# Projection stage: layer-norm row scaling moved from GpSimd to the Vector engine, with statistics and scaling reordered within the Vector step

A Trainium2 kernel in raw Bass, reviewed for correctness before it was run.

## The reference

~~~python
import numpy as np
import jax
import jax.numpy as jnp
def _softmax(x, axis=-1):
    return jax.nn.softmax(x, axis=axis)
def _gelu(x):
    return jax.nn.gelu(x, approximate=True)
def _silu(x):
    return jax.nn.silu(x)
def _sigmoid(x):
    return jax.nn.sigmoid(x)
def _layernorm(x, axis=-1, eps=1e-05):
    m = jnp.mean(x, axis=axis, keepdims=True)
    v = jnp.var(x, axis=axis, keepdims=True)
    return (x - m) / jnp.sqrt(v + eps)
def _scatter_add(tgt, idx, src, axis=0):
    return tgt.at[idx].add(src)
def _segment_sum(src, seg, n):
    return jax.ops.segment_sum(src, seg, n)
kernel_name = 'mk_seq_preln_d1_jaxref_r8_cdaf72'
def setup_inputs(seed: int=0):
    np.random.seed(seed)
    _w = jnp.asarray
    def _L0_attn_setup():
        import jax, jax.numpy as jnp
        import numpy as np
        E = 128
        H = 16
        HD = E // H
        MAX_REL = 20
        key = jax.random.key(seed)
        ks = jax.random.split(key, 12)
        B, S = (4, 128)
        def lin_w(k):
            return jax.random.normal(k, (E, E), dtype=jnp.float32) * (1.0 / np.sqrt(E))
        return {'hidden_states': jax.random.normal(ks[0], (B, S, E), dtype=jnp.float32), 'Wq': lin_w(ks[1]), 'bq': jnp.zeros((E,), jnp.float32), 'Wk': lin_w(ks[2]), 'bk': jnp.zeros((E,), jnp.float32), 'Wv': lin_w(ks[3]), 'bv': jnp.zeros((E,), jnp.float32), 'Wo': lin_w(ks[4]), 'bo': jnp.zeros((E,), jnp.float32), 'rel_k': jax.random.uniform(ks[5], (2 * MAX_REL + 1, HD), jnp.float32, -0.24, 0.24), 'rel_v': jax.random.uniform(ks[6], (2 * MAX_REL + 1, HD), jnp.float32, -0.24, 0.24)}
    _L0_attn_in = _L0_attn_setup()
    def _L0_ffn_setup():
        import jax, jax.numpy as jnp
        import numpy as np
        DIM = 128
        HIDDEN = 384
        SCALE = 1.0 / 127.0
        def _dequant(w_int, dtype):
            return w_int.astype(dtype) * jnp.asarray(SCALE, dtype)
        key = jax.random.key(seed)
        k_x, k_g, k_u, k_d = jax.random.split(key, 4)
        x = jax.random.normal(k_x, (4, 256, DIM), dtype=jnp.float32)
        w_gate = jax.random.randint(k_g, (HIDDEN, DIM), -127, 128, dtype=jnp.int32)
        w_up = jax.random.randint(k_u, (HIDDEN, DIM), -127, 128, dtype=jnp.int32)
        w_down = jax.random.randint(k_d, (DIM, HIDDEN), -127, 128, dtype=jnp.int32)
        return {'x': x, 'w_gate': w_gate, 'w_up': w_up, 'w_down': w_down}
    _L0_ffn_in = _L0_ffn_setup()
    _d = {'L0_attn_hidden_states': _L0_attn_in['hidden_states'], 'L0_attn_Wq': _L0_attn_in['Wq'], 'L0_attn_bq': _L0_attn_in['bq'], 'L0_attn_Wk': _L0_attn_in['Wk'], 'L0_attn_bk': _L0_attn_in['bk'], 'L0_attn_Wv': _L0_attn_in['Wv'], 'L0_attn_bv': _L0_attn_in['bv'], 'L0_attn_Wo': _L0_attn_in['Wo'], 'L0_attn_bo': _L0_attn_in['bo'], 'L0_attn_rel_k': _L0_attn_in['rel_k'], 'L0_attn_rel_v': _L0_attn_in['rel_v'], 'L0_ffn_w_gate': _L0_ffn_in['w_gate'], 'L0_ffn_w_up': _L0_ffn_in['w_up'], 'L0_ffn_w_down': _L0_ffn_in['w_down']}
    _x0 = _d['L0_attn_hidden_states']
    _d['L0_attn_hidden_states'] = jax.random.normal(jax.random.fold_in(jax.random.key(seed), 1), (16, 512, 128), dtype=_x0.dtype)
    del _x0
    return _d
def reference(L0_attn_hidden_states, L0_attn_Wq, L0_attn_bq, L0_attn_Wk, L0_attn_bk, L0_attn_Wv, L0_attn_bv, L0_attn_Wo, L0_attn_bo, L0_attn_rel_k, L0_attn_rel_v, L0_ffn_w_gate, L0_ffn_w_up, L0_ffn_w_down):
    def _L0_attn_ref(hidden_states, Wq, bq, Wk, bk, Wv, bv, Wo, bo, rel_k, rel_v):
        import jax, jax.numpy as jnp
        import numpy as np
        E = 128
        H = 16
        HD = E // H
        MAX_REL = 20
        B, S, _ = hidden_states.shape
        scale = jnp.sqrt(jnp.float32(HD))
        def proj(W, b):
            return (hidden_states @ W.T + b).reshape(B, S, H, HD).transpose(0, 2, 1, 3)
        q = proj(Wq, bq)
        k = proj(Wk, bk)
        v = proj(Wv, bv)
        pos = jnp.arange(S)
        idx = jnp.clip(pos[None, :] - pos[:, None], -MAX_REL, MAX_REL) + MAX_REL
        rk2 = rel_k[idx]
        rv2 = rel_v[idx]
        attn1 = jnp.einsum('bhqd,bhkd->bhqk', q, k)
        attn2 = jnp.einsum('bhqd,qkd->bhqk', q, rk2)
        attn = jax.nn.softmax((attn1 + attn2) / scale, axis=-1)
        w1 = jnp.einsum('bhqk,bhkd->bhqd', attn, v)
        w2 = jnp.einsum('bhqk,qkd->bhqd', attn, rv2)
        x = (w1 + w2).transpose(0, 2, 1, 3).reshape(B, S, E)
        out = x @ Wo.T + bo
        return out
    def _L0_ffn_ref(x, w_gate, w_up, w_down):
        import jax, jax.numpy as jnp
        import numpy as np
        DIM = 128
        HIDDEN = 384
        SCALE = 1.0 / 127.0
        def _dequant(w_int, dtype):
            return w_int.astype(dtype) * jnp.asarray(SCALE, dtype)
        wg = _dequant(w_gate, x.dtype)
        wu = _dequant(w_up, x.dtype)
        wd = _dequant(w_down, x.dtype)
        gate = jnp.einsum('bsd,hd->bsh', x, wg)
        up = jnp.einsum('bsd,hd->bsh', x, wu)
        h = jax.nn.silu(gate) * up
        return jnp.einsum('bsh,dh->bsd', h, wd)
    x = L0_attn_hidden_states
    x = x + _L0_attn_ref(_layernorm(x, axis=-1), L0_attn_Wq, L0_attn_bq, L0_attn_Wk, L0_attn_bk, L0_attn_Wv, L0_attn_bv, L0_attn_Wo, L0_attn_bo, L0_attn_rel_k, L0_attn_rel_v)
    x = x + _L0_ffn_ref(_layernorm(x, axis=-1), L0_ffn_w_gate, L0_ffn_w_up, L0_ffn_w_down)
    return x
_drawn_inputs = setup_inputs
def setup_inputs(seed=0):
    import zlib
    import numpy as np
    out = dict(_drawn_inputs(seed))
    spreads = {'L0_attn_bq': (0.0, 0.53),
     'L0_attn_bk': (0.0, 0.8),
     'L0_attn_bv': (0.0, 0.1),
     'L0_attn_bo': (0.0, 0.1)}
    factors = {'L0_attn_rel_k': 2.784}
    for name, (base, spread) in spreads.items():
        noise = np.random.default_rng([zlib.crc32(name.encode()), seed]).standard_normal(out[name].shape)
        drawn = base * np.exp(spread * noise) if base else spread * noise
        out[name] = jnp.asarray(drawn.astype(out[name].dtype))
    for name, factor in factors.items():
        out[name] = (out[name] * factor).astype(out[name].dtype)
    return out
~~~

## The kernel before

This version passed the check below.

Parts that the change does not touch are left out, as marked.

~~~python
from contextlib import ExitStack
import numpy as np
import concourse.bass as bass
from concourse import mybir
F32 = mybir.dt.float32
BF16 = mybir.dt.bfloat16
I32 = mybir.dt.int32
ALU = mybir.AluOpType
ACT = mybir.ActivationFunctionType
AX_X, AX_XY = mybir.AxisListType.X, mybir.AxisListType.XY
ONES_BF16 = float(np.array([0x3F803F80], np.uint32).view(np.float32)[0])
P = 128
B, S, E = 16, 512, 128
H, HD = 16, 8
REL = 20
NREL = 2 * REL + 1
T = S // P
U = B * T
F = 384
FC = F // P
EPS = 1e-5
SLOTS = 6
K_SLOT = {0: (0, 3, 5), 1: (1, 4), 2: (2,)}
Q_SLOT = {0: (0, 1, 2), 1: (3, 4), 2: (5,)}
PARTS = 3
OPR = SLOTS * HD
GROW = 96
DROW = GROW + 3
ROWS = DROW + 3
HG = 8
NG = H // HG
SUB = T * NG
QB = 2
QROW = 64
QROWS = QROW * (QB - 1) + OPR
WB = 8
WR = P // (WB * HD)
CW = -(-REL // WB) * WB
# ... lines 39 to 41 left out
ZLO_W = ZLO_0 + P
ZHI_0 = -QB
ZHI_W = ZHI_0 + REL + P
EXT_0 = 176
EXT = 2 * EXT_0 + 1
VW = 2 * T * H * V16
VGW = VW + 4 * T * H
# ... lines 49 to 75 left out
class Memory:
    def __init__(self, nc, ctx):
        self.nc, self.ctx = nc, ctx
    def sb(self, name, shape, dt=F32):
        return self.ctx.enter_context(self.nc.sbuf_tensor(name, shape, dt))
    def ps(self, name, shape, dt=F32):
        return self.ctx.enter_context(self.nc.psum_tensor(name, shape, dt))
    def sem(self, name):
        return self.ctx.enter_context(self.nc.semaphore(name))
def setup_constants(nc, m, k, d):
    s_ld, s_id, s_z, s_vg, s_v = (m.sem("su_" + n) for n in ("loaded", "pool", "zero", "values", "vector"))
    ones = m.sb("su_ones", [P, P])
    wgi = m.sb("su_wgi", [P, F], I32)
# ... lines 89 to 119 left out
    with nc.Block() as block:
        @block.sync
        def _(sp):
            sp.wait_ge(s_z, 1)
            for dst, src in loads:
                sp.dma_start(dst, src).then_inc(s_ld, 16)
        @block.gpsimd
        def _(pool):
            n = 0
            def link(ins):
                nonlocal n
                n += 1
                ins.then_inc(s_id, 1)
                pool.wait_ge(s_id, n)
            link(nc.gpsimd.memset(ones[:, :], 1.0))
            link(nc.gpsimd.memset(k["ident"][:, :], 0.0))
            link(nc.gpsimd.affine_select(out=k["ident"][:, :], in_=k["ident"][:, :], compare_op=ALU.not_equal, fill=1.0,
                                         base=0, pattern=[[-1, P]], channel_multiplier=1))
            for b in range(WR):
                w = k["wmask"][b * WB * HD:(b + 1) * WB * HD, :]
                link(nc.gpsimd.affine_select(out=w, in_=ones[b * WB * HD:(b + 1) * WB * HD, 0:WB], compare_op=ALU.is_ge, fill=0.0,
                                             base=-HD * (WB - 1), pattern=[[HD, WB]], channel_multiplier=1))
                link(nc.gpsimd.affine_select(out=w, in_=w, compare_op=ALU.is_ge, fill=0.0,
                                             base=HD * WB - 1, pattern=[[-HD, WB]], channel_multiplier=-1))
            link(nc.gpsimd.memset(k["red"][:, :, :], 0.0))
            for p in range(2):
                nc.gpsimd.memset(k["q"][p][:, :, :], 0.0)
                nc.gpsimd.memset(k["qd"][p][:, :, :], 0.0)
                nc.gpsimd.memset(k["vg"][p][:, 0:VW], 0.0).then_inc(s_vg, 1)
        @block.scalar
        def _(act):
# ... lines 151 to 158 left out
        def _(dve):
# ... lines 160 to 165 left out
            for tile in (z, rkj, slot):
                ins = nc.vector.memset(tile[:, :], 0.0)
            ins.then_inc(s_z, 1)
            nc.vector.memset(k["k"][0][0:GROW, :, :], 0.0)
            nc.vector.memset(k["k"][0][GROW:P, :, :].rearrange("p h t -> p (h t)").bitcast(F32), ONES_BF16)
            dve.wait_ge(s_ld, 16 * len(loads))
            dve.wait_ge(s_id, 3 + 2 * WR + 1)
            link(nc.vector.tensor_scalar(z[:, 0:ZLO_W], z[:, 0:ZLO_W], rkj[:, 0:1], None, ALU.subtract))
            link(nc.vector.tensor_scalar(z[:, ZLO_W:], z[:, ZLO_W:], rkj[:, 1:2], None, ALU.subtract))
            for part in range(PARTS):
                link(nc.vector.tensor_copy(zp[:, :], z[:, :]))
                if part == 0:
                    link(nc.vector.tensor_scalar(k["z"][:, :], zp[:, :], slot[:, 0:1], None, ALU.mult))
                else:
                    link(nc.vector.scalar_tensor_tensor(out=k["z"][:, :], in0=zp[:, :], scalar=slot[:, part:part + 1],
                                                        in1=k["z"][:, :], op0=ALU.mult, op1=ALU.add))
                if part < PARTS - 1:
                    link(nc.vector.tensor_tensor(z[:, :], z[:, :], zp[:, :], ALU.subtract))
            for name, nq, side in (("tvd", P, 0), ("tvm", CW, 0), ("tvp", CW, 1)):
                v = k[name][:, :].rearrange("p (q d) -> p q d", d=HD)
                link(nc.vector.tensor_tensor(v, v, bc(rvb[:, side, :], 1, nq), ALU.subtract))
            link(nc.vector.tensor_tensor(k["bk0"][:, :], bkc[:, :], rkc[:, 0:1], ALU.add))
            for side in range(2):
                link(nc.vector.tensor_tensor(k["bv2"][:, side, :].rearrange("p (h d) -> p h d", d=HD),
                                             bvb[:, :].rearrange("p (h d) -> p h d", d=HD),
                                             bc(rvb[:, side, :], 1, H), ALU.add))
            link(nc.vector.tensor_reduce(hm[:, :], k["ident"][:, :].rearrange("p (d h) -> p h d", h=H), AX_X, ALU.add))
            link(nc.vector.tensor_scalar(rkd[:, :], rkc[:, :], rkc[:, 0:1], None, ALU.subtract))
            link(nc.vector.tensor_scalar(k["relend"][:, :], hm[:, :], rkd[:, NREL - 1:NREL], None, ALU.mult))
            for i in range(2):
                link(nc.vector.tensor_tensor(k["relbd"][:, i, :].rearrange("p (h r) -> p h r", h=H),
                                             bc(rkd[:, 1 + REL * i:1 + REL * (i + 1)], 1, H),
                                             bc(hm[:, :], 2, REL), ALU.mult))
            link(nc.vector.tensor_reduce(k["red"][:, :, 0:HD],
                                         k["ident"][:, :].rearrange("p (b j d) -> p b d j", b=WR, d=HD), AX_X, ALU.add))
            link(nc.vector.tensor_scalar(k["minus"][:, :], k["ident"][:, :], -1.0, None, ALU.mult))
            dve.wait_ge(s_vg, 2)
            for p in range(2):
                nc.vector.memset(k["vg"][p][:, 0:VW].rearrange("p (n c) -> p n c", c=V16)[:, :, HD:HD + 1], 1.0)
            link(nc.vector.memset(k["eps"][:, :], EPS))
            link(nc.vector.memset(k["root"][:, :], -0.5))
            link(nc.vector.memset(k["one"][:, :], 1.0))
def layernorm_statistics(nc, x, tmp, link, s_var):
    for t in range(T):
        ins = nc.vector.bn_stats(tmp["st"][:, t, :], x[:, t, :])
    link(ins)
    nc.vector.memset(tmp["gap"][:, :], 0.0)
    for t in range(T):
        ins = nc.vector.bn_aggr(tmp["mv"][:, t, :], tmp["st"][:, t, :])
    ins.then_inc(s_var, 1)
def inverse_deviation(nc, pool, k, tmp, at, s_var, s_eps, s_rstd):
    pool.wait_ge(s_var, at.count(1, 1))
    nc.gpsimd.tensor_tensor(tmp["std"][:, :], tmp["mv"][:, :, 1], k["eps"][:, 0:1].to_broadcast([P, T]), ALU.add).then_inc(s_eps, 1)
    pool.wait_ge(s_eps, at.count(1, 1))
    nc.gpsimd.tensor_tensor(tmp["rstd"][:, :], tmp["std"][:, :], k["root"][:, 0:1].to_broadcast([P, T]), ALU.pow).then_inc(s_rstd, 1)
def layernorm_rows(engine, x, xn, tmp):
    for t in range(T):
        ins = engine.tensor_scalar(xn[:, t, :], x[:, t, :], tmp["mv"][:, t, 0:1], tmp["rstd"][:, t:t + 1],
                                      ALU.subtract, ALU.mult)
    return ins
def load_score_operands(sp, k, d, batch, p):
    for name, dst, slots_of in (("kop", k["k"][p], K_SLOT), ("qop", k["q"][p], Q_SLOT)):
        for part, slots in slots_of.items():
            src = d[name][bass.ds(batch, 1), part].rearrange("o (d h) t -> (o d) h t", h=H)
            if name == "qop":
                sp.dma_start(dst[slots[0] * HD:(slots[-1] + 1) * HD, :, :], bc(src, 0, len(slots))).then_inc(k["kq_in"][p], 16)
            else:
                for n in slots:
                    sp.dma_start(dst[n * HD:(n + 1) * HD, :, :], src).then_inc(k["kq_in"][p], 16)
def stage_project(nc, m, k, d):
    X = [m.sb(f"a_x{p}", [P, T, E]) for p in range(2)]
    xn = m.sb("a_xn", [P, T, E])
    xnT = m.sb("a_xnT", [P, S])
    QF = [m.sb(f"a_qf{p}", [P, S]) for p in range(2)]
    PB = [m.sb(f"a_parts{p}", [P, 2, PARTS, S], BF16) for p in range(2)]
    VT = k["vg"]
    qr = m.sb("a_qr", [P, S])
    db, dr = m.sb("a_db", [P, 3, T * H], BF16), m.sb("a_dr", [P, T * H])
    gr, idle = m.sb("a_gr", [P, T, H]), m.sb("a_idle", [P, 1])
    tmp = {"st": m.sb("a_st", [P, T, 6]), "mv": m.sb("a_mv", [P, T, 2]), "std": m.sb("a_std", [P, T]),
           "rstd": m.sb("a_rstd", [P, T]), "gap": m.sb("a_gap", [P, 1])}
    pT, pq, pk, pv = (m.ps(f"a_p{n}", [P, S]) for n in "tqkv")
    pd = m.ps("a_pd", [P, T * H])
    pr = m.ps("a_pr", [P, 2, S])
    names = ("x_in0", "x_in1", "var", "eps", "rstd", "xn", "xT", "xTs", "proj", "qevac", "kevac", "kless", "kpart", "qsplit", "ksplit", "vevac",
             "ends", "dsplit", "rel", "relmax", "vdone", "out0", "out1", "dv", "stats", "pl")
    s = {n: m.sem("a_s_" + n) for n in names}
    x_in, out = ([s[f"{n}{p}"] for p in range(2)] for n in ("x_in", "out"))
    NLINK = 3
    NOUT = 2 + 1
    def at0(c):
        return At(0, c, 2, B)
    with nc.Block() as block:
        @block.sync
        def _(sp):
            def load_x(at):
                sp.dma_start(X[at.c % 2][:, :, :],
                             d["x"][bass.ds(at.count(), 1)].rearrange("o (t p) e -> p (o t) e", p=P)).then_inc(x_in[at.c % 2], 16)
            load_x(at0(0))
            load_x(at0(1))
            def step(at):
                p = at.c % 2
                if at.plus(2).exists():
                    sp.wait_ge(s["xn"], at.count(1, 1))
                    load_x(at.plus(2))
                if not at.plus(1).exists():
                    for b in range(2):
                        sp.wait_ge(out[b], 16 * NOUT * (B // 2 - 1))
                        load_score_operands(sp, k, d, b, b)
                dsts = [d[n][bass.ds(at.count(), 1)].rearrange("o s p t -> p (o s) t") for n in ("qop", "kop")]
                for n, ready in ((0, "qsplit"), (1, "ksplit")):
                    sp.wait_ge(s[ready], at.count(1, 1))
                    sp.dma_start(dsts[n], PB[p][:, n, :, :]).then_inc(out[p], 16)
                sp.wait_ge(s["vdone"], at.count(1, 1))
                sp.dma_start(d["vg"][bass.ds(at.count(), 1)].rearrange("o p t -> p (o t)"), VT[p][:, :]).then_inc(out[p], 16)
            run(sp, step, 2, B)
            for p in range(2):
                sp.wait_ge(out[p], 16 * NOUT * B // 2)
        @block.tensor
        def _(pe):
            def transposes(at):
                pe.wait_ge(s["xn"], at.count(1, 1))
                if at.since(1):
                    pe.wait_ge(s["xTs"], at.count())
                for t in range(T):
                    ins = nc.tensor.transpose(pT[:, t * P:(t + 1) * P], xn[:, t, :], k["ident"][:, :])
                ins.then_inc(s["xT"], 1)
            def project(at, n):
                if n == 0:
                    pe.wait_ge(s["xTs"], at.count(1, 1))
                    if at.since(1):
                        pe.wait_ge(s["qevac"], at.count())
                if n == 1 and at.since(1):
                    pe.wait_ge(s["ksplit"], at.count())
# ... lines 300 to 325 left out
                pe.wait_ge(s[("kevac", "kpart")[part]], at.count(1, 1))
                nc.tensor.matmul(pk[:, :], k["minus"][:, :], PB[at.c % 2][:, 1, part, :],
                                 start=False, stop=True, skip_group_check=True).then_inc(s["kless"], 1)
            transposes(at0(0))
            for n in range(3):
                project(at0(0), n)
            subtract_k_part(at0(0), 0)
            def step(at):
                after = at.plus(1)
                ends(at)
                relative_terms(at, 0)
                if after.exists():
                    transposes(after)
                subtract_k_part(at, 1)
                for t in range(1, T):
                    relative_terms(at, t)
                    if after.exists():
                        project(after, t - 1)
                if after.exists():
                    subtract_k_part(after, 0)
            run(pe, step, 2, B)
        @block.scalar
        def _(act):
            def rows(at):
                act.wait_ge(s["xT"], at.count(1, 1))
                if at.since(1):
                    act.wait_ge(s["proj"], at.count(3))
                nc.scalar.copy(xnT[:, :], pT[:, :]).then_inc(s["xTs"], 1)
            def part(at, n, part, bank):
                bias = k[("bq", "bk0")[n]][:, 0:1]
                return nc.scalar.activation(PB[at.c % 2][:, n, part, :], bank[:, :], ACT.Identity, bias=bias)
            def projected(at):
                act.wait_ge(s["proj"], at.count(3, 1))
                if at.since(2):
                    act.wait_ge(out[at.c % 2], at.even(1) * (16 * NOUT))
                part(at, 0, 0, pq)
                nc.scalar.activation(QF[at.c % 2][:, :], pq[:, :], ACT.Identity, bias=k["bq"][:, 0:1]).then_inc(s["qevac"], 1)
                act.wait_ge(s["proj"], at.count(3, 2))
                part(at, 1, 0, pk).then_inc(s["kevac"], 1)
                act.wait_ge(s["kless"], at.count(2, 1))
                part(at, 1, 1, pk).then_inc(s["kpart"], 1)
            rows(at0(0))
            projected(at0(0))
            def step(at):
                if at.plus(1).exists():
                    rows(at.plus(1))
                act.wait_ge(s["kless"], at.count(2, 2))
                part(at, 1, 2, pk).then_inc(s["ksplit"], 1)
                if at.plus(1).exists():
                    projected(at.plus(1))
            run(act, step, 2, B)
        @block.gpsimd
        def _(pool):
            def deviation(at):
                inverse_deviation(nc, pool, k, tmp, at, s["var"], s["eps"], s["rstd"])
            def normalise(at):
                pool.wait_ge(s["rstd"], at.count(1, 1))
                if at.since(1):
                    pool.wait_ge(s["xT"], at.count())
                nc.gpsimd.tensor_tensor(idle[:, :], k["eps"][:, :], k["eps"][:, :], ALU.add)
                layernorm_rows(nc.gpsimd, X[at.c % 2], xn, tmp).then_inc(s["xn"], 1)
            for b in range(2):
                deviation(at0(b))
                normalise(at0(b))
            def step(at):
                p = at.c % 2
                pool.wait_ge(s["qevac"], at.count(1, 1))
                if at.since(1):
                    pool.wait_ge(s["qsplit"], at.count())
                nc.gpsimd.tensor_tensor(qr[:, :], QF[p][:, :], PB[p][:, 0, 0, :], ALU.subtract)
                nc.gpsimd.tensor_tensor(PB[p][:, 0, 1, :], QF[p][:, :], PB[p][:, 0, 0, :], ALU.subtract).then_inc(s["pl"], 1)
                pool.wait_ge(s["pl"], at.count(1, 1))
                nc.gpsimd.tensor_tensor(PB[p][:, 0, 2, :], qr[:, :], PB[p][:, 0, 1, :], ALU.subtract).then_inc(s["qsplit"], 1)
                if at.plus(2).exists():
                    deviation(at.plus(2))
                    normalise(at.plus(2))
            run(pool, step, 2, B)
        @block.vector
        def _(dve):
            def linker(at, done):
                def link(ins):
                    nonlocal done
                    done += 1
                    ins.then_inc(s["dv"], 1)
                    dve.wait_ge(s["dv"], at.count(NLINK, done))
                return link
            def statistics(at):
                p = at.c % 2
                def link(ins):
                    ins.then_inc(s["stats"], 1)
                    dve.wait_ge(s["stats"], at.count(1, 1))
                dve.wait_ge(x_in[p], at.even(1) * 16 + 16)
                if at.since(1):
                    dve.wait_ge(s["xn"], at.count())
                layernorm_statistics(nc, X[p], tmp, link, s["var"])
            for b in range(2):
                statistics(at0(b))
            def step(at):
                p = at.c % 2
                link = linker(at, 0)
                def maxima(t):
                    dve.wait_ge(s["rel"], at.count(T, t + 1))
                    nc.vector.tensor_reduce(gr[:, t, :], pr[:, :, 0:H * REL].rearrange("p c (h r) -> p h c r", h=H), AX_XY,
                                            ALU.max).then_inc(s["relmax"], 1)
                dve.wait_ge(s["ends"], at.count(1, 1))
                link(nc.vector.tensor_copy(db[:, 0, :], pd[:, :]))
                nc.vector.tensor_tensor(dr[:, :], pd[:, :], db[:, 0, :], ALU.subtract).then_inc(s["dsplit"], 1)
                maxima(0)
                maxima(1)
                dve.wait_ge(s["proj"], at.count(3, 3))
                for side in range(2):
                    o = VT[p][:, side * VW // 2:(side + 1) * VW // 2].rearrange("p (t h c) -> p t h c", t=T, h=H)
                    ins = nc.vector.tensor_tensor(o[:, :, :, 0:HD], pv[:, :].rearrange("p (t h d) -> p t h d", t=T, h=H),
                                                  bc(k["bv2"][:, side, :].rearrange("p (h d) -> p h d", h=H), 1, T), ALU.add)
                ins.then_inc(s["vevac"], 1)
                maxima(2)
                dve.wait_ge(s["dsplit"], at.count(1, 1))
                link(nc.vector.tensor_copy(db[:, 1, :], dr[:, :]))
                link(nc.vector.tensor_tensor(db[:, 2, :], dr[:, :], db[:, 1, :], ALU.subtract))
                nc.vector.tensor_copy(VT[p][:, VW + T * H:VGW], db[:, :, :].rearrange("p c n -> p (c n)"))
                maxima(3)
                dve.wait_ge(s["relmax"], at.count(T, T))
                nc.vector.tensor_scalar(VT[p][:, VW:VW + T * H].rearrange("p (t h) -> p t h", t=T), gr[:, :, :], 0.0, None,
                                        ALU.max).then_inc(s["vdone"], 1)
                if at.plus(2).exists():
                    statistics(at.plus(2))
            run(dve, step, 2, B)
def stage_attend(nc, m, k, d):
    K, Q, VG = k["k"], k["q"], k["vg"]
    QD = k["qd"]
    PR = [m.sb(f"b_p{p}", [P, T, H, P]) for p in range(2)]
    WM = m.sb("b_wm", [P, 2, P // (2 * WR * WB), H, WB])
    XT = m.sb("b_xt", [P, NQ4 * P])
    XN = [m.sb(f"b_xn{p}", [P, E]) for p in range(2)]
    RD = m.sb("b_rd", [P, H])
    MX = [m.sb(f"b_mx{p}", [P, H]) for p in range(2)]
    nm, r1, r2 = (m.sb(f"b_{n}", [P, H]) for n in ("nm", "r1", "r2"))
    NP = m.sb("b_np", [P, 6, H], BF16)
    MT = m.sb("b_mt", [6 * H, P], BF16)
    idb = m.sb("b_idb", [P, P], BF16)
    SC = [m.ps(f"b_s{p}", [P, 2, S]) for p in range(2)]
    PA = [m.ps(f"b_a{p}", [P, S]) for p in range(2)]
    PV = m.ps("b_pv", [P, NQ4 * P])
    MI = m.ps("b_mi", [P, S])
    names = ("init", "a_ready", "a_used", "s_ready", "p_ready", "w_ready", "w_masked", "pv_ready", "xt_ready", "rd",
             "mp_ready", "mt_ready", "mt_copied", "xtt_ready", "norm", "m_out", "m_in", "xo_out0", "xo_out1",
             "qd_ready", "dv", "v_in0", "v_in1")
    s = {n: m.sem("b_s_" + n) for n in names}
    v_in, xo_out = ([s[f"{n}{p}"] for p in range(2)] for n in ("v_in", "xo_out"))
    kq_in = k["kq_in"]
    NKQ = PARTS + SLOTS
    MCH = 6
    SCALE = float(1.0 / np.sqrt(np.float32(HD)))
    PER = 2 * T
    def at0(c):
        return At(0, c, PER, U)
    def window(t, i):
        return abs(t - i) <= 1
    def blocks(t, i, g):
        half = P // QB // 2
        return {0: range(half * g, half * (g + 1)), -1: range(REL // QB), 1: range((P - REL) // QB, P // QB)}.get(t - i, range(0))
    def row_heads(i, c):
        other = (40, 48, 48, 40, 56, 24, 24, 40)
        work = np.cumsum([0] + [(2 if n // NG == i else 1) * H + len(blocks(n // NG, i, n % NG)) + other[n] for n in range(SUB)])
        first, last = (int(round(H * w / work[-1])) for w in work[c:c + 2])
        return range(first, last)
    with nc.Block() as block:
        @block.sync
        def _(sp):
            def load_v(at):
                p = (at.c // T) % 2
                sp.dma_start(VG[p][:, :], d["vg"][bass.ds(at.it * 2 + at.c // T, 1)].rearrange("o p c -> (o p) c")).then_inc(v_in[p], 16)
            def guard_rows(at):
                sp.wait_ge(s["mt_copied"], at.count(1, 1))
                sp.dma_start(d["gt"][at.c % 2], MT[:, :]).then_inc(s["m_out"], 16)
                sp.wait_ge(s["m_out"], at.count(16, 16))
                p, i = (at.c // T) % 2, at.c % T
                sp.dma_start(Q[p][GROW:ROWS, :, i * P:(i + 1) * P], d["gt"][at.c % 2].rearrange("(c h) q -> c h q", h=H))\
                    .then_inc(s["m_in"], 16)
            load_v(at0(0))
            load_v(at0(T))
# ... lines 507 to 523 left out
            for p in range(2):
                sp.wait_ge(xo_out[p], 16 * U // 2)
        @block.gpsimd
        def _(pool):
            def unit(at):
                p, i = (at.c // T) % 2, at.c % T
                one = bc(k["one"][0:OPR, 0:1].to_broadcast([OPR, H]), 2, P // QB)
                if i == 0:
                    pool.wait_ge(kq_in[p], (at.even(T) + 1) * (16 * NKQ))
                if at.since(2):
                    pool.wait_ge(s["s_ready"], at.count(SUB, -SUB))
                for j in range(QB):
                    src = Q[p][0:OPR, :, i * P + j:(i + 1) * P:QB]
                    ins = nc.gpsimd.tensor_tensor(QD[at.c % 2][QROW * j:QROW * j + OPR, :, j:P:QB], src, one, ALU.mult)
                ins.then_inc(s["qd_ready"], 1)
            run(pool, unit, PER, U)
        @block.tensor
        def _(pe):
# ... lines 542 to 625 left out
            MIB = MI[0:6 * H, 0:P // 2].bitcast(BF16)
# ... lines 627 to 716 left out
        def _(dve):
# ... lines 718 to 742 left out
            def keep_values(at, half):
# ... lines 744 to 746 left out
                nc.vector.tensor_tensor(WM[:, half, :, :, :].rearrange("p g h q -> p (g h) q"),
                                        MI[:, :].rearrange("p (n q) -> p n q", q=WB),
                                        bc(k["wmask"][:, :], 1, S // WB), ALU.mult).then_inc(s["w_masked"], 1)
            def normalise(at):
                dve.wait_ge(s["xtt_ready"], at.count(1, 1))
                v = MI[:, :].rearrange("p (n c) -> p n c", c=32)
                nc.vector.reciprocal(RD[:, :], v[:, :, HD]).then_inc(s["rd"], 1)
                dve.wait_ge(s["rd"], at.count(1, 1))
                if at.since(2):
                    dve.wait_ge(xo_out[at.c % 2], at.even(1) * 16)
                xn = XN[at.c % 2][:, :].rearrange("p (a g d) -> p g a d", a=NQ4, d=HD)
                nc.vector.tensor_tensor(xn, MI[:, :].rearrange("p (g a c) -> p g a c", g=NQ4, a=NQ4)[:, :, :, 0:HD],
                                        bc(RD[:, :].rearrange("p (g a) -> p g a", g=NQ4), 3, HD), ALU.mult).then_inc(s["norm"], 1)
            row_max(at0(0), range(H))
            guard_parts(at0(0))
            row_max(at0(1), range(H))
            def unit(at):
# ... lines 764 to 766 left out
                for c in range(SUB):
                    heads = row_heads(at.c % T, c) if at.plus(2).exists() else ()
                    row_max(at.plus(2), heads[:2])
                    if before.exists():
                        if c in (1, 2):
                            keep_values(before, c - 1)
                        if c == 4:
                            normalise(before)
                    row_max(at.plus(2), heads[2:])
            run(dve, unit, PER, U)
            end = at0(U - 1)
            keep_values(end, 0)
            keep_values(end, 1)
            normalise(end)
def stage_output(nc, m, k, d):
    XA, X, X1 = ([m.sb(f"c_{n}{p}", [P, T, E]) for p in range(2)] for n in ("xa", "x", "x1"))
    XNT = [m.sb(f"c_xnT{p}", [P, S]) for p in range(2)]
    xn, fin, aT = m.sb("c_xn", [P, T, E]), m.sb("c_fin", [P, T, E]), m.sb("c_aT", [P, S])
    sg, hh = m.sb("c_sg", [P, FC, S]), m.sb("c_hh", [P, FC, S])
    tmp = {"st": m.sb("c_st", [P, T, 6]), "mv": m.sb("c_mv", [P, T, 2]), "std": m.sb("c_std", [P, T]),
           "rstd": m.sb("c_rstd", [P, T]), "gap": m.sb("c_gap", [P, 1])}
    pA, pT, py, po = (m.ps(f"c_p{n}", [P, S]) for n in ("a", "t", "y", "o"))
    PG, PU = ([m.ps(f"c_p{n}{p}", [P, S]) for p in range(2)] for n in "gu")
    names = ("in0", "in1", "xb", "aT", "aTs", "y", "x1", "var", "eps", "rstd", "xn", "xT", "xTs", "gate", "up", "silu", "hid",
             "down", "fin", "out", "dv")
    s = {n: m.sem("c_s_" + n) for n in names}
# ... lines 793 to 795 left out
    with nc.Block() as block:
        @block.sync
        def _(sp):
# ... lines 799 to 811 left out
            sp.wait_ge(s["out"], 16 * B)
        @block.gpsimd
        def _(pool):
            def biased(at):
                x = X[at.c % 2]
                pool.wait_ge(x_in[at.c % 2], at.even(1) * 32 + 32)
                nc.gpsimd.tensor_tensor(x[:, :, :], x[:, :, :], bc(k["bo"][:, :], 1, T), ALU.add).then_inc(s["xb"], 1)
            def deviation(at):
                inverse_deviation(nc, pool, k, tmp, at, s["var"], s["eps"], s["rstd"])
            biased(at0(0))
            deviation(at0(0))
            biased(at0(1))
            def step(at):
                if at.plus(1).exists():
                    deviation(at.plus(1))
                if at.plus(2).exists():
                    biased(at.plus(2))
            run(pool, step, 2, B)
        @block.tensor
        def _(pe):
# ... lines 832 to 845 left out
            def row_transposes(at):
                pe.wait_ge(s["xn"], at.count(1, 1))
                if at.since(1):
                    pe.wait_ge(s["xTs"], at.count())
                for t in range(T):
                    ins = nc.tensor.transpose(pT[:, t * P:(t + 1) * P], xn[:, t, :], k["ident"][:, :])
                ins.then_inc(s["xT"], 1)
            def gate_and_up(at, c):
                n = (at.c * FC + c) % 2
# ... lines 855 to 874 left out
                after = at.plus(1)
                gate_and_up(at, 0)
                if after.exists():
                    output_projection(after)
                for c in range(1, FC):
                    gate_and_up(at, c)
                for c in range(FC):
                    down(at, c)
                if after.exists():
                    row_transposes(after)
                if at.plus(2).exists():
                    attention_transposes(at.plus(2))
            run(pe, step, 2, B)
        @block.scalar
        def _(act):
            def transposed_attention(at):
                act.wait_ge(s["aT"], at.count(1, 1))
                if at.since(1):
                    act.wait_ge(s["y"], at.count())
                nc.scalar.copy(aT[:, :], pA[:, :]).then_inc(s["aTs"], 1)
            def transposed_rows(at):
                act.wait_ge(s["xT"], at.count(1, 1))
                nc.scalar.copy(XNT[at.c % 2][:, :], pT[:, :]).then_inc(s["xTs"], 1)
            transposed_attention(at0(0))
            transposed_attention(at0(1))
            transposed_rows(at0(0))
            def step(at):
                for c in range(FC):
                    act.wait_ge(s["gate"], at.count(FC, c + 1))
                    if at.since(1):
                        act.wait_ge(s["hid"], at.count(FC, c - FC + 1))
                    nc.scalar.activation(sg[:, c, :], PG[(at.c * FC + c) % 2][:, :], ACT.Silu).then_inc(s["silu"], 1)
                if at.plus(1).exists():
                    transposed_rows(at.plus(1))
                if at.plus(2).exists():
                    transposed_attention(at.plus(2))
            run(act, step, 2, B)
        @block.vector
        def _(dve):
            def residual(at):
                p = at.c % 2
                if at.since(2):
                    dve.wait_ge(s["fin"], at.count(1, -1))
                dve.wait_ge(s["y"], at.count(1, 1))
                dve.wait_ge(s["xb"], at.count(1, 1))
                nc.vector.tensor_tensor(X1[p][:, :, :], py[:, :].rearrange("p (t e) -> p t e", t=T), X[p][:, :, :], ALU.add).then_inc(s["x1"], 1)
                dve.wait_ge(s["x1"], at.count(1, 1))
                def link(ins):
                    ins.then_inc(s["dv"], 1)
                    dve.wait_ge(s["dv"], at.count(1, 1))
                layernorm_statistics(nc, X1[p], tmp, link, s["var"])
            def normalise(at):
                dve.wait_ge(s["rstd"], at.count(1, 1))
                if at.since(1):
                    dve.wait_ge(s["xT"], at.count())
                layernorm_rows(nc.vector, X1[at.c % 2], xn, tmp).then_inc(s["xn"], 1)
            def hidden(at, c):
                dve.wait_ge(s["silu"], at.count(FC, c + 1))
                dve.wait_ge(s["up"], at.count(FC, c + 1))
                if at.since(1):
                    dve.wait_ge(s["down"], at.count())
                nc.vector.tensor_tensor(hh[:, c, :], sg[:, c, :], PU[(at.c * FC + c) % 2][:, :], ALU.mult).then_inc(s["hid"], 1)
            residual(at0(0))
            normalise(at0(0))
            def step(at):
                after = at.plus(1)
                hidden(at, 0)
                if after.exists():
                    residual(after)
                hidden(at, 1)
                if after.exists():
                    normalise(after)
                hidden(at, 2)
                dve.wait_ge(s["down"], at.count(1, 1))
                if at.since(1):
                    dve.wait_ge(s["out"], at.count(16))
                nc.vector.tensor_tensor(fin[:, :, :], po[:, :].rearrange("p (t e) -> p t e", t=T), X1[at.c % 2][:, :, :], ALU.add).then_inc(s["fin"], 1)
            run(dve, step, 2, B)
def program(nc, d):
    for name, shape, dt in (("qop", (B, PARTS, P, S), BF16), ("kop", (B, PARTS, P, S), BF16),
                            ("vg", (B, P, VGW), F32), ("xo", (U, P, E), F32),
                            ("gt", (2, 6 * H, P), BF16)):
        d[name] = nc.dram_tensor("scratch_" + name, shape, dt, kind="Internal").ap()
    with ExitStack() as keep:
        m = Memory(nc, keep)
        k = {"ident": m.sb("ident", [P, P]), "wmask": m.sb("wmask", [P, WB]),
             "red": m.sb("red", [P, WR, V16]), "z": m.sb("z", [P, ZLO_W + ZHI_W], BF16),
             "tvd": m.sb("tvd", [P, P * HD]), "tvm": m.sb("tvm", [P, CW * HD]), "tvp": m.sb("tvp", [P, CW * HD]),
             "wq": m.sb("wq", [P, P]), "wk": m.sb("wk", [P, P]), "wv": m.sb("wv", [P, P]), "wo": m.sb("wo", [P, P]),
             "bq": m.sb("bq", [P, 1]), "bk0": m.sb("bk0", [P, 1]), "relend": m.sb("relend", [P, H]),
             "bv2": m.sb("bv2", [P, 2, P]), "bo": m.sb("bo", [P, P]), "relbd": m.sb("relbd", [P, 2, H * REL], BF16),
             "wg": m.sb("wg", [P, F]), "wu": m.sb("wu", [P, F]), "wd": m.sb("wd", [P, FC, P]), "eps": m.sb("eps", [P, 1]), "root": m.sb("root", [P, 1]), "one": m.sb("one", [P, 1]),
             "minus": m.sb("minus", [P, P], BF16),
             "kq_in": [m.sem(f"kq_in{p}") for p in range(2)],
             "k": [m.sb(f"k{p}", [P, H, S], BF16) for p in range(2)],
             "q": [m.sb(f"q{p}", [P, H, S], BF16) for p in range(2)],
             "qd": [m.sb(f"qd{p}", [P, H, P], BF16) for p in range(2)],
             "vg": [m.sb(f"vg{p}", [P, VGW]) for p in range(2)]}
        for stage in (setup_constants, stage_project, stage_attend, stage_output):
            with ExitStack() as ctx:
                stage(nc, Memory(nc, ctx), k, d)
def kernel(**inputs):
    import concourse.bacc as _bacc
    from concourse.bass_utils import run_bass_kernel_spmd as _run
    a = {n.removeprefix("L0_"): np.asarray(v) for n, v in inputs.items()}
    rel_k, rel_v = a["attn_rel_k"], a["attn_rel_v"]
    def by_d(w):
        return w.reshape(H, HD, *w.shape[1:]).swapaxes(0, 1).reshape(P, *w.shape[1:])
    clipped = np.clip(np.arange(-EXT_0, EXT_0 + 1), -REL, REL) + REL
    arrays = {
        "x": a["attn_hidden_states"],
# ... lines 986 to 989 left out
        "rkj": np.tile(rel_k[[0, NREL - 1]].T, (SLOTS, 1)),
# ... lines 991 to 996 left out
    d = {n[3:]: nc.dram_tensor(n, v.shape, mybir.dt.from_np(v.dtype), kind="ExternalInput").ap() for n, v in arrays.items()}
    d["out"] = nc.dram_tensor("out", (B, S, E), F32, kind="ExternalOutput").ap()
# ... lines 999 to 1002 left out
~~~

## The change

The change takes the row scaling of the first layer norm off GpSimd, which is slow at elementwise work, and issues it as `nc.vector.tensor_scalar`, as the output stage already does. GpSimd keeps only the small add-eps and power steps in `deviation`. In each Vector step, the statistics of batch n+2 now come before the last relative maximum. GpSimd can therefore compute the reciprocal deviation while Vector finishes the values, and the scaling closes the step. The wait on `xn` inside `statistics` and the `idle` scratch tile are dropped.

~~~diff
--- before.py
+++ after.py
@@ -217,11 +217,11 @@
     pool.wait_ge(s_var, at.count(1, 1))
     nc.gpsimd.tensor_tensor(tmp["std"][:, :], tmp["mv"][:, :, 1], k["eps"][:, 0:1].to_broadcast([P, T]), ALU.add).then_inc(s_eps, 1)
     pool.wait_ge(s_eps, at.count(1, 1))
     nc.gpsimd.tensor_tensor(tmp["rstd"][:, :], tmp["std"][:, :], k["root"][:, 0:1].to_broadcast([P, T]), ALU.pow).then_inc(s_rstd, 1)
-def layernorm_rows(engine, x, xn, tmp):
+def layernorm_rows(nc, x, xn, tmp):
     for t in range(T):
-        ins = engine.tensor_scalar(xn[:, t, :], x[:, t, :], tmp["mv"][:, t, 0:1], tmp["rstd"][:, t:t + 1],
+        ins = nc.vector.tensor_scalar(xn[:, t, :], x[:, t, :], tmp["mv"][:, t, 0:1], tmp["rstd"][:, t:t + 1],
                                       ALU.subtract, ALU.mult)
     return ins
 def load_score_operands(sp, k, d, batch, p):
     for name, dst, slots_of in (("kop", k["k"][p], K_SLOT), ("qop", k["q"][p], Q_SLOT)):
@@ -240,9 +240,9 @@
     PB = [m.sb(f"a_parts{p}", [P, 2, PARTS, S], BF16) for p in range(2)]
     VT = k["vg"]
     qr = m.sb("a_qr", [P, S])
     db, dr = m.sb("a_db", [P, 3, T * H], BF16), m.sb("a_dr", [P, T * H])
-    gr, idle = m.sb("a_gr", [P, T, H]), m.sb("a_idle", [P, 1])
+    gr = m.sb("a_gr", [P, T, H])
     tmp = {"st": m.sb("a_st", [P, T, 6]), "mv": m.sb("a_mv", [P, T, 2]), "std": m.sb("a_std", [P, T]),
            "rstd": m.sb("a_rstd", [P, T]), "gap": m.sb("a_gap", [P, 1])}
     pT, pq, pk, pv = (m.ps(f"a_p{n}", [P, S]) for n in "tqkv")
     pd = m.ps("a_pd", [P, T * H])
@@ -377,17 +377,10 @@
         @block.gpsimd
         def _(pool):
             def deviation(at):
                 inverse_deviation(nc, pool, k, tmp, at, s["var"], s["eps"], s["rstd"])
-            def normalise(at):
-                pool.wait_ge(s["rstd"], at.count(1, 1))
-                if at.since(1):
-                    pool.wait_ge(s["xT"], at.count())
-                nc.gpsimd.tensor_tensor(idle[:, :], k["eps"][:, :], k["eps"][:, :], ALU.add)
-                layernorm_rows(nc.gpsimd, X[at.c % 2], xn, tmp).then_inc(s["xn"], 1)
-            for b in range(2):
-                deviation(at0(b))
-                normalise(at0(b))
+            deviation(at0(0))
+            deviation(at0(1))
             def step(at):
                 p = at.c % 2
                 pool.wait_ge(s["qevac"], at.count(1, 1))
                 if at.since(1):
@@ -397,9 +390,8 @@
                 pool.wait_ge(s["pl"], at.count(1, 1))
                 nc.gpsimd.tensor_tensor(PB[p][:, 0, 2, :], qr[:, :], PB[p][:, 0, 1, :], ALU.subtract).then_inc(s["qsplit"], 1)
                 if at.plus(2).exists():
                     deviation(at.plus(2))
-                    normalise(at.plus(2))
             run(pool, step, 2, B)
         @block.vector
         def _(dve):
             def linker(at, done):
@@ -414,13 +406,17 @@
                 def link(ins):
                     ins.then_inc(s["stats"], 1)
                     dve.wait_ge(s["stats"], at.count(1, 1))
                 dve.wait_ge(x_in[p], at.even(1) * 16 + 16)
-                if at.since(1):
-                    dve.wait_ge(s["xn"], at.count())
                 layernorm_statistics(nc, X[p], tmp, link, s["var"])
+            def normalise(at):
+                dve.wait_ge(s["rstd"], at.count(1, 1))
+                if at.since(1):
+                    dve.wait_ge(s["xT"], at.count())
+                layernorm_rows(nc, X[at.c % 2], xn, tmp).then_inc(s["xn"], 1)
             for b in range(2):
                 statistics(at0(b))
+                normalise(at0(b))
             def step(at):
                 p = at.c % 2
                 link = linker(at, 0)
                 def maxima(t):
@@ -442,14 +438,16 @@
                 dve.wait_ge(s["dsplit"], at.count(1, 1))
                 link(nc.vector.tensor_copy(db[:, 1, :], dr[:, :]))
                 link(nc.vector.tensor_tensor(db[:, 2, :], dr[:, :], db[:, 1, :], ALU.subtract))
                 nc.vector.tensor_copy(VT[p][:, VW + T * H:VGW], db[:, :, :].rearrange("p c n -> p (c n)"))
+                if at.plus(2).exists():
+                    statistics(at.plus(2))
                 maxima(3)
                 dve.wait_ge(s["relmax"], at.count(T, T))
                 nc.vector.tensor_scalar(VT[p][:, VW:VW + T * H].rearrange("p (t h) -> p t h", t=T), gr[:, :, :], 0.0, None,
                                         ALU.max).then_inc(s["vdone"], 1)
                 if at.plus(2).exists():
-                    statistics(at.plus(2))
+                    normalise(at.plus(2))
             run(dve, step, 2, B)
 def stage_attend(nc, m, k, d):
     K, Q, VG = k["k"], k["q"], k["vg"]
     QD = k["qd"]
@@ -926,9 +924,9 @@
             def normalise(at):
                 dve.wait_ge(s["rstd"], at.count(1, 1))
                 if at.since(1):
                     dve.wait_ge(s["xT"], at.count())
-                layernorm_rows(nc.vector, X1[at.c % 2], xn, tmp).then_inc(s["xn"], 1)
+                layernorm_rows(nc, X1[at.c % 2], xn, tmp).then_inc(s["xn"], 1)
             def hidden(at, c):
                 dve.wait_ge(s["silu"], at.count(FC, c + 1))
                 dve.wait_ge(s["up"], at.count(FC, c + 1))
                 if at.since(1):
~~~

## The check

The check is the build for the chip, then a run in the instruction-level simulator with its race detector on. The run must end, and the outputs must be finite and agree with the reference within bounds. The ways it can end:

A. it passes
B. a data race: two accesses to the same memory (SBUF, PSUM or DRAM) that nothing orders, a PSUM bank conflict among them
C. a semaphore race: a wait that different increments can meet, or an increment or clear that is not ordered with a wait and can change what the wait sees
D. deadlock or hang: instructions wait on each other for ever, whether the build finds the cycle, the simulator stops, or the run times out
E. NaN or inf turns up in an output or on the way
F. wrong values: finite, but they differ from the reference by more than the check allows
G. a read of memory that was never written or still holds another tile's data, or an access out of bounds
H. the build refuses the kernel: no space, an operand or instruction that the hardware rules do not allow, or a check of the builder such as low-precision accumulation
I. the chip stops the program with an error

## The review, before the run

Notation: n is the batch whose step runs. Vector step n now does statistics(n+2), then `maxima(3)` and `vdone`, then normalise(n+2).

**`tmp["mv"]` and `tmp["st"]`, single buffers that lost a guard.** `statistics` no longer waits on `xn`.
- GpSimd reads `mv` in the eps add. Vector has already passed `dve.wait_ge(s["rstd"], at.count(1, 1))` for the previous batch, and that increment follows `s_eps`, so this read is over.
- The other reader is `layernorm_rows`, now on Vector. The tightest case is the prologue, where statistics(1) directly follows normalise(0).
- There, the first `bn_stats` touches only `st` and `X[1]`. `link(ins)` then waits for `stats` >= 2 before `bn_aggr` writes `mv`. That increment sits on a Vector instruction issued after the scaling.
- `st` was last read by the previous `bn_aggr`, covered by the chain var, rstd, Vector wait.

**`tmp["std"]` and `tmp["rstd"]`.** GpSimd overwrites them in deviation(n+2) after `pool.wait_ge(s_var, at.count(1, 1))`, value n+3.
- Vector raises that count after normalise(n+1), which itself waited for rstd >= n+2.
- So the earlier power has finished reading `std` and the earlier scaling has finished reading `rstd`. The prologue pair deviation(0), deviation(1) closes the same way.

**Scaling operands.** The `mv` read follows `bn_aggr` through var, GpSimd, rstd and a Vector wait. The output stage uses the same pattern on Vector without an idle instruction.

**`xn`.** Transposes(n+1) must finish before normalise(n+2) writes; `dve.wait_ge(s["xT"], at.count())` asks for n+2, exactly that count. PE reads after `xn`, raised on the last of four in-order row instructions.

**`X[p]`.** Sync reloads with batch n+2 after xn >= n+1, so normalise(n) has finished reading. Statistics waits on `x_in[p]`, with counts unchanged, and Vector's later scaling inherits that wait.

**Deadlock, the place of least trust.** Vector can now block in mid-step and again at step end.
- statistics(n+2) needs sync step n to have issued the load. That needs sync step n-1 past qsplit, ksplit and vdone of n-1, none of which depends on Vector step n.
- normalise(n+2) needs rstd n+3. GpSimd step n supplies it after qsplit(n) and var n+3, and Vector raised var earlier in the same step.
- It also needs xT n+2. PE step n issues transposes(n+1) before `relative_terms(at, 1)`, so Vector's `maxima(3)` has already passed it. Those transposes need xn n+2, from Vector step n-1, or from the prologue when n = 0.
- In the prologue, normalise(1) needs xT >= 1, and transposes(0) needs only xn >= 1.
- `maxima(3)` needs projections 0 and 1 of n+1. They rest on xTs, qevac(n) and ksplit(n), not on the new Vector waits.

**Lost indirect ordering.** `xn` used to carry GpSimd progress to PE and sync. The old wait in PE step n reached only GpSimd step n-1, so it could never have covered qsplit(n). `QF` and `PB` reuse is guarded by `out[p]` in `projected`, whose count includes the qsplit DMA. `VT` reuse reaches Vector through `out`, `kevac` and `ends`, unchanged.

**Counts.** Vector raises `var`, `stats` and `xn` once per batch; GpSimd raises `eps` and `rstd` once per batch. `NLINK = 3` still matches three links. Both calls for n+2 sit under the same `exists()`, matching GpSimd's deviation.

**Values and build.** This is the same fp32 subtract and multiply, with two fp32 [P,1] scalars and every operand starting at partition 0. No PSUM access is added. `idle` has no remaining use, and both callers of `layernorm_rows` pass `nc`.

Chances: A 93%, B 2.5%, C 1%, D 2%, E 0.3%, F 0.5%, G 0.2%, H 0.4%, I 0.1%.

Forecast: A

## The result

The version passed the check.

## Why

Two runs decide this: the version before and the version after both passed. What remains is why the new order holds, and the printed lines close the risky places. Here n is the batch of the current step.

**`mv` without the `xn` wait.** `mv` is one buffer with two readers. GpSimd's eps add for a batch finishes before `s_rstd` rises, and Vector passes `dve.wait_ge(s["rstd"], at.count(1, 1))` before it scales that batch.
- The scaling itself is now on Vector. In the prologue statistics(1) follows normalise(0) directly. `bn_aggr` comes only after `dve.wait_ge(s["stats"], at.count(1, 1))`, met by a `bn_stats` issued after the scaling.
- The prologue loop had to interleave. With both statistics ahead of both scalings and no `xn` wait, the second `bn_aggr` could overwrite `mv` while GpSimd's eps add for batch 0 read it, and batch 0 would then be scaled with batch 1's mean (not run).

**`rstd` and `std`.** GpSimd rewrites them after `pool.wait_ge(s_var, at.count(1, 1))`. For batch n+2 that count comes from a `bn_aggr` issued after normalise(n+1), which read the previous `rstd` and had waited for the power that read `std`.

**`xn` and `X[p]`.** normalise(n+2) waits for xT >= n+2, so the transposes of batch n+1 have read `xn`. Sync reloads `X[p]` after `sp.wait_ge(s["xn"], at.count(1, 1))`, raised by the last of four row instructions, so normalise(n) has finished reading.

**Blocking order in Vector.** Within step n the order is statistics(n+2), then `maxima(3)` and `vdone`, then normalise(n+2).
- statistics(n+2) waits for a load that sync step n issues. Sync first needs `vdone` of batch n-1, raised in Vector step n-1. It then needs xn >= n+1, raised by normalise(n) in Vector step n-2 or in the prologue. Both lie behind Vector.
- normalise(n+2) waits for rstd n+3. GpSimd step n supplies it from var n+3, which Vector raised earlier in the same step.
- It also waits for the transposes of batch n+1. PE step n issues them before `relative_terms(at, 1)`, and they need xn n+2 from Vector step n-1 or the prologue.
- Had the scaling been put ahead of `statistics` in the step, Vector would wait first for rstd n+3. GpSimd, the holder, would wait in `deviation` for a var that Vector raises only further down: a deadlock (not run).

**Ordering that `xn` used to carry.** Formerly `xn` came from GpSimd and, outside the prologue, after `qsplit` of the same GpSimd step. Reuse of `QF` and `PB` does not lean on that: ACT waits on `out[p]`, whose count includes the DMA issued after `qsplit`. For `VT`, PE waits on `kevac` before `ends(at)`, and ACT raises `kevac` after its `out[p]` wait.

**Values.** The arithmetic is the same subtract and multiply in fp32, with fp32 per-partition scalars.

The evidence does not settle how the omitted lines of `project`, `ends` and `relative_terms` order their banks, though the change leaves them alone. It also gives no timing, so it does not show whether the move saves time.

## On a chip

Speed is open: by the Trainium skill's SBUF page, a Vector `tensor_scalar` in a 2-port mode holds the port pair shared with GpSimd for the whole instruction, so the scaling and GpSimd's split work may block each other. The Vector page also warns that a same-engine result read as a scalar can be stale without a semaphore; in the code the path from `bn_aggr` to the scaling passes through `var`, `eps` and `rstd`, so that hazard looks covered, but no chip run is shown.

## The review in hindsight

The review forecast A and was right. The deciding step was replacing the dropped `xn` wait with named orderings: "`link(ins)` then waits for `stats` >= 2 before `bn_aggr` writes `mv`" at the tightest place, the prologue, and the var-to-rstd round trip for GpSimd's read. It also asked what other engines had gained from `xn` being raised by GpSimd, and closed that with `out[p]`.

One gap is small but real. In the deadlock part, the load for statistics(n+2) is traced only to sync step n-1. Sync step n's own `sp.wait_ge(s["xn"], at.count(1, 1))` is not placed there, although `xn` had just become a Vector increment. It closes because normalise(n) lies in Vector step n-2 or in the prologue; the review's `X[p]` paragraph quotes the count but uses it only for the buffer hazard.

## What to carry to other kernels

When work moves to another engine, list every semaphore whose incrementing engine changes. For each waiter, check both the buffer it protects and any progress of the old engine that it carried along. When a wait is dropped because reader and writer now share an engine, check whether the pair still needs a semaphore there, since on a chip a read soon after a same-engine write can be stale. Then find the remaining readers on other engines and name the wait that covers them, in the prologue as well as in the steady state. Then lay out the new order inside the engine's step and check that no wait depends, directly or through other engines, on an increment that this engine makes after that wait.
